# A change to a kernel

A Trainium2 kernel in raw Bass. Each change is traced through the code before it is run; then its result is given, and at the end why.

## The inputs

The reference program's inputs, by name, type and shape:

~~~text
x: float32 [3125, 64]
src: int32 [53125]
dst: int32 [53125]
edge_attr_8: float32 [53125, 8]
L0_gnn_Wq: float32 [64, 64]
L0_gnn_bq: float32 [64]
L0_gnn_Wk: float32 [64, 64]
L0_gnn_bk: float32 [64]
L0_gnn_Wv: float32 [64, 64]
L0_gnn_bv: float32 [64]
L0_gnn_Wo: float32 [64, 64]
L0_gnn_bo: float32 [64]
L1_gnn_W_P_w: float32 [64, 128]
L1_gnn_W_P_b: float32 [128]
L1_gnn_W_pos: float32 [1, 128]
L1_gnn_qT: float32 [2, 128, 128]
L1_gnn_kT: float32 [2, 128, 128]
L1_gnn_vT: float32 [2, 128, 128]
L1_gnn_ln_scale: float32 [2, 128]
L1_gnn_ln_bias: float32 [2, 128]
L1_gnn_inv_w: float32 [128, 64]
L1_gnn_inv_b: float32 [64]
~~~

## The kernel

This version passes the check below. Parts that the changes do not touch are left out, as marked.

~~~python
import itertools
from contextlib import ExitStack
import concourse.bass as bass
from concourse import mybir
P = 128
N = 3125
E = 53125
D0, H0 = 64, 8
DM, H1 = 128, 4
LAYERS = 2
NB = -(-N // P)
NPAD = NB * P
TG = 4
SLOTS = 4
RING = 10
HI = 32
W0P = 2 + H0
VW0 = 96
PB = 512 // VW0
NP = -(-NB // PB)
BIG = 1.0e38
CB = 4
EC = -(-E // P)
TAIL = E - (EC - 1) * P
EG = 4
NEG = EC // EG
QUAD = 4
SIZES = [1, 3] + [QUAD] * 24 + [3, 1]
ENDS = list(itertools.accumulate(SIZES))
NQ = len(SIZES)
T = 440
NG = T // TG
BC = 8
FAR = -1000
CLAMPED = "the vector engine clamps the block numbers to the last block"
PC = EC // 4
STEPS = 3
CG = EC // EG
INV = 2
# ... lines 40 to 45 stand in the diff
FIRST = [OWN[C - 1]] + OWN[:C - 1]
assert (2 + AHEAD) * EG * P // 2 <= (NP - 1) * T
assert NB % CB == 1 and N % P and ENDS[-1] == NEG and NPAD - N < P
assert T * P + P > E + NB * (P - 1) and T % BC == 0 and BC % TG == 0
assert EC % 4 == 0 and PC % EG == 0 and T * (LOW - 1) < 1 << 24 and NPAD * P < LOW * LOW and T <= 512
def turned_groups(g):
    per, first = 4 * (2 * NB + 1) // STEPS // 4, 4 * NG // 4
    at = lambda n: min(CG, max(0, (n - per) * CG // (first - per - 3)))
    return range(at(g), at(g + 1))
assert turned_groups(NG - 4).stop == CG and 4 <= INV * EG // 2
assert all(m // (PC // EG) < (g + 1) * STEPS // (2 * NB + 1) for g in range(NG) for m in turned_groups(g))
def build(nc, x, src, dst, edge_attr, wq, bq, wk, bk, wv, bv, wo, bo, wp, wpb, wpos, qT, kT, vT,
          ln_scale, ln_bias, inv_w, inv_b, out):
    f32, i32, f16, bf16 = mybir.dt.float32, mybir.dt.int32, mybir.dt.float16, mybir.dt.bfloat16
    ALU = mybir.AluOpType
    ACT = mybir.ActivationFunctionType
    AX = mybir.AxisListType
    ds = bass.ds
    ctx = ExitStack()
    with ctx:
        def sb(name, shape, dt=f32):
            return ctx.enter_context(nc.sbuf_tensor(name, shape, dt))
        def dram(name, shape, dt=f32):
            return nc.dram_tensor(name, shape, dt, kind="Internal").ap()
        def sem(name):
            return ctx.enter_context(nc.semaphore(name))
        def sems(name, n):
            return [sem(f"{name}{k}") for k in range(n)]
        sorted_d = dram("sorted_d", [P * T, W0P])
        segT0_d = dram("segT0_d", [T, P], bf16)
        segT1_d = dram("segT1_d", [T, P], bf16)
        kv0_d = dram("kv0_d", [NPAD, 2 * D0])
        kv1_d = [dram(f"kv1_{l}_d", [NPAD, 2 * DM]) for l in range(LAYERS)]
        ident = sb("ident", [P, P])
        ident16 = sb("ident16", [P, P], f16)
        ones_below = sb("ones_below", [P, 2 * P])
        ones, below = ones_below[:, 0:P], ones_below[:, P:2 * P]
        above = sb("above", [P, P])
        after = sb("after", [P, P])
# ... lines 85 to 88 left out
        S0 = sb("S0", [P, T, W0P])
        rows0 = sb("rows0", [P, EC], i32)
# ... lines 91 to 93 left out
        tiles = sb("tiles", [P, T], i32)
        blk0, off0, blk1 = tiles[0:1, :], tiles[32:33, :], tiles[64:65, :]
        span0 = sb("span0", [1, HI], i32)
        lane1 = sb("lane1", [P, EC], f16)
        low1 = sb("low1", [P, EC], f16)
        high1 = sb("high1", [P, EC], f16)
        back1 = sb("back1", [P, EC])
        S1 = sb("S1", [P, T, 2], i32)
        seg1 = gate0[:, 0:T]
        arena = sb("arena", [P, T * D0 + 256])
        work = sb("work", [P, 5632])
        def taker(tensor, taken):
            at = [taken]
            def take(*shape, dt=f32):
# ... lines 108 to 110 left out
                words = size if dt in (f32, i32) else -(-size // 2)
# ... lines 112 to 122 left out
        src1, dst1 = take(EC, dt=i32), take(EC, dt=i32)
        digit_i = take(EC, dt=i32)
        khi, klo = take(EC, dt=f16), take(EC, dt=f16)
        keyc = take(EC)
        A16 = take(2, EG, HI, dt=f16)
        B16 = take(2, EG, P, dt=f16)
        AT = take(2, EG, P)[0:HI]
        diag = take(2 * EG, P, dt=f16)
        zeros16 = take(P, dt=f16)
        Hs = take(2, P + 2)[0:HI]
# ... lines 133 to 136 left out
        lane_i = take(QUAD * EG, dt=i32)
        cnt, incl, seed = take(P)[0:HI], take(P)[0:HI], take(P)[0:HI]
        look = take(4)[0:HI]
        per_lane = take(QUAD * EG)
        tiles_i = take(2, dt=i32)[0:HI, 0:1]
        tiles_f, ends0 = (take(1)[0:HI] for _ in range(2))
        ge0_all = take(T)
        ge0, klo_f = ge0_all[0:HI], ge0_all[:, 0:EC]
# ... lines 145 to 149 left out
        high16 = take(AHEAD, EG, HI, dt=f16)
        attr = work[:, P:P + EC * H0].rearrange("p (a b) -> p a b", a=EC)
        kvst = attr.rearrange("p a b -> p (a b)")[:, 0:NB * 2 * D0].rearrange("p (a b) -> p a b", a=NB)
# ... lines 153 to 155 left out
        blk_f = take(EC, dt=f16)
        tot1, cnt1, end1, base1, ge1 = take(NB), take(NB), take(NB), take(NB), take(T)[0:NB]
        cnt1_i = take(NB, dt=i32)
        sel1, endp1 = take(NB)[0:NB], take(2)[0:NB, 0:1]
        word_i = take(EC, dt=i32)
        A1 = take(NB, EC, dt=f16)
        M1 = take(NB, PC)
        place1 = take(EC, dt=i32)
        place_f = take(EC)
        ones1 = take(PC)
        digit1 = take(PC, dt=i32)
# ... lines 167 to 217 left out
        iota_t = chunks[:, NB * D0:NB * D0 + T]
# ... lines 219 to 230 left out
        banks = [PS[:, n * 512:(n + 1) * 512] for n in range(8)]
# ... lines 232 to 235 left out
        s_ends = sem("s_ends")
        s_attr = sem("s_attr")
        s_v = sem("s_v")
        s_key = sem("s_key")
# ... lines 240 to 244 left out
        s_tiles = sem("s_tiles")
        s_starts = sem("s_starts")
        s_seed = sem("s_seed")
        s_look0 = sem("s_look0")
        s_ge0 = sem("s_ge0")
        s_blk0 = sem("s_blk0")
        s_span = sem("s_span")
# ... lines 252 to 260 left out
        s_pay = sem("s_pay")
        s_paya = sem("s_paya")
        s_sc0 = sem("s_sc0")
        s_pat = sem("s_pat")
        s_fill = sem("s_fill")
# ... lines 266 to 328 left out
        s_clear = sem("s_clear")
        s_dist1 = sem("s_dist1")
        s_R1 = sem("s_R1")
        s_RT1 = sem("s_RT1")
        s_qe1 = sem("s_qe1")
        s_prod1 = sem("s_prod1")
        s_red1 = sem("s_red1")
        s_clip1 = sem("s_clip1")
        s_exp1 = sem("s_exp1")
        s_vw1 = sem("s_vw1")
        s_sum1 = sem("s_sum1")
        s_num = sem("s_num")
        s_var1 = sem("s_var1")
        s_std1 = sem("s_std1")
        s_y = sem("s_y")
        s_yT = sem("s_yT")
        s_fin = sem("s_fin")
        s_add = sem("s_add")
        s_kv0 = sems("s_kv0_", SLOTS)
        s_kv1 = sems("s_kv1_", RING)
        s_segb0 = sems("s_segb0_", 4)
        s_segb1 = sems("s_segb1_", 4)
        vcount = [0]
        def vstep(ins):
            vcount[0] += 1
            ins.then_inc(s_v, 1)
            nc.vector.wait_ge(s_v, vcount[0])
        def vlag(ins):
            vcount[0] += 1
            ins.then_inc(s_v, 1)
            nc.vector.wait_ge(s_v, vcount[0] - 1)
        def since(eng, semaphore, value):
            if value > 0:
                eng.wait_ge(semaphore, value)
        H = banks[0][0:HI, 0:P]
        KEYS = [banks[2 + n][:, 0:2 * P] for n in range(2)]
        LOOK = [banks[4 + n][:, 0:2 * (P + 2)].rearrange("p (j e) -> p j e", j=2) for n in range(2)]
# ... lines 366 to 372 stand in the diff
            most = (EC - 1) * P
            sp.wait_ge(s_tail, 1)
            for to, at in ((src1, src), (dst1, dst)):
                sp.dma_start(to[:, 0:EC - 1], at[0:most].rearrange("(p t) -> p t", p=P)).then_inc(s_ends, 16)
                sp.dma_start(to[0:TAIL, EC - 1:EC], at[most:E].rearrange("(p t) -> p t", t=1)
                             ).then_inc(s_ends, 16)
            load_x(sp)
            sp.dma_start(attr[:, 0:EC - 1, :], edge_attr[0:most].rearrange("(p t) h -> p t h", p=P)
                         ).then_inc(s_attr, 16)
            sp.dma_start(attr[0:TAIL, EC - 1, :], edge_attr[most:E]).then_inc(s_attr, 16)
            load_weights(sp)
            sp.wait_ge(s_pat, 1)
            sp.dma_start(sorted_d.rearrange("(p t) w -> p t w", p=P), S0[:, :, :]).then_inc(s_fill, 16)
        def sorted_sync(sp):
            sp.wait_ge(s_sc0, 16 * EC)
            sp.wait_ge(s_tab0, 16 * C)
            rows = sorted_d.rearrange("(p t) w -> p t w", p=P)
            sp.dma_start(S0[:, 0:HEAD * TG, :], rows[:, 0:HEAD * TG, :]).then_inc(s_head, 16)
            sp.dma_start(S0[:, HEAD * TG:T, :], rows[:, HEAD * TG:T, :]).then_inc(s_S, 16)
        iota_h = iota16[:, 0:HI].unsqueeze(1).to_broadcast([P, EG, HI])
        iota_l = iota16[:, :].unsqueeze(1).to_broadcast([P, EG, P])
        def highs(to, g):
            cols = slice(g * EG, g * EG + EG)
            return nc.vector.tensor_tensor(to, iota_h, khi[:, cols].unsqueeze(2).to_broadcast([P, EG, HI]),
                                           ALU.is_equal)
        def lows(to, g):
            cols = slice(g * EG, g * EG + EG)
            return nc.vector.tensor_tensor(to, iota_l, klo[:, cols].unsqueeze(2).to_broadcast([P, EG, P]),
                                           ALU.is_equal)
        def onehots(g, b):
            highs(A16[:, b, :, :], g)
            lows(B16[:, b, :, :], g).then_inc(s_oh, 1)
        def keys_vector(dve):
            dve.wait_ge(s_ends, 64)
            vstep(nc.vector.tensor_scalar(digit_i, dst1, 7, None, ALU.logical_shift_right))
            vstep(nc.vector.tensor_copy(khi, digit_i))
            vstep(nc.vector.tensor_scalar(digit_i, dst1, P - 1, None, ALU.bitwise_and))
# ... lines 410 to 420 stand in the diff
                done = highs(high16[:, g % AHEAD, :, :], g)
# ... lines 422 to 428 stand in the diff
            nc.vector.tensor_tensor(seed, incl, cnt, ALU.subtract).then_inc(s_seed, 1)
            vstep(nc.vector.tensor_scalar(tiles_i, incl[:, P - 1:P], float(P - 1), None, ALU.add))
            vstep(nc.vector.tensor_scalar(tiles_i, tiles_i, 7, None, ALU.logical_shift_right))
            nc.vector.tensor_copy(tiles_f, tiles_i).then_inc(s_tiles, 1)
            onehots(0, 0)
            dve.wait_ge(s_tiles, 1)
            for n in range(2):
                nc.vector.tensor_scalar(Hs[:, n, P:P + 1], tiles_f, 1.0, None, ALU.max)
# ... lines 437 to 448 stand in the diff
                    dve.wait_ge(s_h, g * (EG // 2) + 1)
                    since(dve, s_first, g * (EG // 2))
                    onehots(g + 1, 1 - b)
                for j in range(EG):
                    c = g * EG + j
                    u, k = c // 2, c % 2
                    if k == 0:
                        since(dve, s_first, u - 1)
                        dve.wait_ge(s_bc, u + 1)
                    nc.vector.scalar_tensor_tensor(
                        scr[:, u % 2, k, 0:(k + 1) * P], KEYS[u % 2][:, 0:(k + 1) * P], keyc[:, c:c + 1],
                        ones_below[:, (1 - k) * P:2 * P], ALU.is_equal, ALU.mult,
                        accum_out=rank[:, s, j:j + 1])
                    if k == 0:
                        dve.wait_ge(s_look, u + 1)
                    nc.vector.scalar_tensor_tensor(
                        scr2[:, u % 2, k, :], LOOK[u % 2][:, k, 0:P], 1.0, B16[:, b, j, :], ALU.mult, ALU.mult,
                        accum_out=first[:, s, j:j + 1])
                    if k == 1:
                        nc.vector.tensor_copy(more[:, q % 2, s * EG + j - 1:s * EG + j + 1, :],
                                              LOOK[u % 2][:, :, P:P + 2]).then_inc(s_first, 1)
                if g + 1 == ENDS[q]:
                    rows_vector(dve, q)
        def rows_vector(dve, q):
            n, last = SIZES[q] * EG, ENDS[q] * EG
            counts, starts = more[:, q % 2, 0:n, 0], more[:, q % 2, 0:n, 1]
            at, share, ln, ov, recip = place[:, 0:n], ratio[:, 0:n], lane[:, 0:n], over[:, 0:n], per_lane[:, 0:n]
            dve.wait_ge(s_first, last // 2)
            vstep(nc.vector.tensor_tensor(at, rank.rearrange("p a b -> p (a b)")[:, 0:n],
                                          first.rearrange("p a b -> p (a b)")[:, 0:n], ALU.add))
            vstep(nc.vector.reciprocal(recip, counts))
            vstep(nc.vector.scalar_tensor_tensor(share, at, 0.5, recip, ALU.add, ALU.mult))
            vstep(nc.vector.tensor_copy(lane_i[:, 0:n], share))
            vstep(nc.vector.tensor_copy(ln, lane_i[:, 0:n]))
            vstep(nc.vector.tensor_tensor(ov, ln, share, ALU.is_gt))
            vstep(nc.vector.tensor_tensor(ln, ln, ov, ALU.subtract))
# ... lines 485 to 487 left out
            nc.vector.tensor_tensor(rows0[:, last - n:last], ln, at, ALU.add).then_inc(s_row, 1)
            dve.wait_ge(s_row, q + 1)
        def tables0_vector(dve):
            dve.wait_ge(s_blk0, 1)
            vstep(nc.vector.tensor_scalar(blk_bc, BLOCKS0, float(NB - 1), None, ALU.min))
            nc.vector.tensor_copy(blk0, blk_bc[0:1, :])
            for k in range(NP - 1):
                done = nc.vector.tensor_scalar(step0[:, k, :], blk_bc[32:33, :], float(PB * (k + 1)), float(512 - PB * VW0),
                                               ALU.is_ge, ALU.mult)
            vstep(done)
            for k in range(1, NP - 1):
                vstep(nc.vector.tensor_tensor(step0[:, 0, :], step0[:, 0, :], step0[:, k, :], ALU.add))
            vstep(nc.vector.scalar_tensor_tensor(off0, blk_bc[32:33, :], float(VW0), step0[:, 0, :], ALU.mult,
                                                 ALU.add))
            nc.vector.tensor_copy(span0[:, :], SPAN).then_inc(s_span, 1)
            vstep(nc.vector.tensor_scalar(blk_bc, blk_bc, float(P), 1.0, ALU.mult, ALU.add))
        def sort_tensor(pe):
            nc.tensor.matmul(H, zeros16[:, 0:HI], zeros16, start=True, stop=True, skip_group_check=True)
            def count(high, low):
                return nc.tensor.matmul(H, high, low, start=False, stop=True, skip_group_check=True)
            for g in range(NEG):
                pe.wait_ge(s_oh, g + 1)
                k = g // 3
                if g % 3 == 2:
                    pe.wait_ge(s_low, k + 1)
                for j in range(EG):
                    done = count(high16[:, g % AHEAD, j, :],
                                 near16[:, k % 2, j, :] if g % 3 == 2 else low16[:, g % AHEAD, j, :])
                done.then_inc(s_ohu, 1)
            pe.wait_ge(s_seed, 1)
            nc.tensor.matmul(H, ident[0:HI, 0:HI], seed, start=True, stop=True,
                             skip_group_check=True).then_inc(s_h, 1)
            pe.wait_ge(s_tiles, 1)
            nc.tensor.matmul(STARTS, above[0:HI, 0:HI], tiles_f, start=True, stop=True).then_inc(s_starts, 1)
            def transposes(g, b):
                pe.wait_ge(s_oh, NEG + g + 1)
                since(pe, s_ats, g)
# ... lines 525 to 538 stand in the diff
                    n = u % 2
                    pe.wait_ge(s_hs, u + 1)
                    count(A16[:, b, 2 * k, :], B16[:, b, 2 * k, :])
                    count(A16[:, b, 2 * k + 1, :], B16[:, b, 2 * k + 1, :]).then_inc(s_h, 1)
                    pe.wait_ge(s_diag, u + 1)
                    since(pe, s_first, u - 1)
                    at = (2 * u) % (2 * EG)
                    nc.tensor.matmul(KEYS[n], ones16[:, :], diag[:, at:at + 2, :].rearrange("p a e -> p (a e)"),
                                     start=True, stop=True).then_inc(s_bc, 1)
                    for j in range(2):
                        done = nc.tensor.matmul(LOOK[n][:, j, :], AT[:, b, 2 * k + j, :], Hs[:, n, :],
                                                start=True, stop=True)
# ... lines 551 to 562 stand in the diff
                since(act, s_ohu, 3 * (k - 1))
                for j in range(EG):
                    c = (3 * k + 2) * EG + j
                    done = nc.scalar.activation(near16[:, k % 2, j, :], iota16[:, :], ACT.Abs, scale=-1.0,
                                                bias=klo_f[:, c:c + 1])
                done.then_inc(s_far, 1)
                act.wait_ge(s_far, k + 1)
                nc.scalar.activation(near16[:, k % 2, :, :], near16[:, k % 2, :, :], ACT.Relu, scale=-1.0,
                                     bias=ones[:, 0:1]).then_inc(s_low, 1)
        def sort_scalar(act):
            act.wait_ge(s_key, 1)
            def diagonals(u):
                for c in (2 * u, 2 * u + 1):
                    done = nc.scalar.activation(diag[:, c % (2 * EG), :], ident16[:, :], ACT.Copy,
                                                scale=keyc[:, c:c + 1])
                done.then_inc(s_diag, 1)
            def transposed(g, b):
                act.wait_ge(s_at, g + 1)
                nc.scalar.copy(AT[:, b, :, :], ATP).then_inc(s_ats, 1)
            def table(n, slot):
                act.wait_ge(s_h, n)
                nc.scalar.copy(Hs[:, slot, 0:P], H).then_inc(s_hs, 1)
            for u in range(EG // 2):
                diagonals(u)
            table(1, 0)
            transposed(0, 0)
            for g in range(NEG):
                for k in range(EG // 2):
                    u = g * (EG // 2) + k
                    if u + 1 < EC // 2:
                        since(act, s_look, u)
                        table(u + 2, (u + 1) % 2)
                    if g + 1 < NEG:
                        since(act, s_bc, u - 1)
                        diagonals(u + EG // 2)
                if g + 1 < NEG:
                    transposed(g + 1, 1 - g % 2)
        def scatter0_gpsimd(gp, q):
            gp.wait_ge(s_row, q + 1)
            for c in range((ENDS[q] - SIZES[q]) * EG, ENDS[q] * EG):
                n = P if c < EC - 1 else TAIL
                gp.indirect_dma_start(
                    out=sorted_d, out_offset=bass.IndirectOffsetOnAxis(ap=rows0[0:n, c:c + 1], axis=0),
                    in_=S0[0:n, c, :], in_offset=None).then_inc(s_sc0, 16)
        def scatters_gpsimd(gp):
            gp.wait_ge(s_fill, 16)
            gp.wait_ge(s_pay, 1)
            gp.wait_ge(s_paya, 1)
            for q in range(NQ):
                scatter0_gpsimd(gp, q)
        def group_vector(dve):
            vstep(nc.vector.tensor_scalar(word_i, src1, 7, None, ALU.logical_shift_right))
            vstep(nc.vector.tensor_copy(blk_f, word_i))
            vstep(nc.vector.tensor_scalar(word_i, src1, P - 1, None, ALU.bitwise_and))
            vstep(nc.vector.scalar_tensor_tensor(place_f, dst1, float(P), word_i, ALU.mult, ALU.add))
            vstep(nc.vector.tensor_scalar(back1[:, :], src1, float(NPAD), None, ALU.is_lt))
            vstep(nc.vector.scalar_tensor_tensor(place1, place_f, 1.0, back1[:, :], ALU.add, ALU.mult))
            vstep(nc.vector.tensor_scalar(word_i, place1, LOW - 1, None, ALU.bitwise_and))
            vstep(nc.vector.tensor_copy(low1[:, :], word_i))
            vstep(nc.vector.tensor_scalar(word_i, place1, LOW.bit_length() - 1, None, ALU.logical_shift_right))
            vstep(nc.vector.tensor_copy(high1[:, :], word_i))
            nc.vector.memset(ones1, 1.0)
            for b in range(NB):
                done = nc.vector.tensor_scalar(A1[:, b, :], blk_f, float(b), None, ALU.is_equal, ALU.add,
                                               accum_out=tot1[:, b:b + 1])
            done.then_inc(s_tot1, 1)
            dve.wait_ge(s_cnt1, 1)
            vstep(nc.vector.tensor_scalar(cnt1_i, COUNTS, float(P - 1), None, ALU.add))
            vstep(nc.vector.tensor_scalar(cnt1_i, cnt1_i, 7, None, ALU.logical_shift_right))
            vstep(nc.vector.tensor_copy(cnt1, cnt1_i))
            vstep(nc.vector.tensor_tensor_scan(end1, ones[:, 0:NB], cnt1, 0.0, ALU.mult, ALU.add))
            vstep(nc.vector.tensor_tensor(base1, end1, cnt1, ALU.subtract))
            vstep(nc.vector.scalar_tensor_tensor(base1, base1, float(P), BEFORE, ALU.mult, ALU.add))
            vstep(nc.vector.tensor_scalar(base1, base1, -1.0, None, ALU.add))
            vstep(nc.vector.scalar_tensor_tensor(sel1, end1[0:NB, :], 1.0, ident[0:NB, 0:NB], ALU.mult,
                                                 ALU.mult, accum_out=endp1))
            nc.vector.tensor_scalar(ge1, iota_t[0:NB, :], endp1, None, ALU.is_ge).then_inc(s_ge1, 1)
            dve.wait_ge(s_blk1, 1)
            vstep(nc.vector.tensor_scalar(blk1, BLOCKS1[64:65, :], float(NB - 1), None, ALU.min))
        def group_step(dve, k, n):
            cols = slice(k * PC, (k + 1) * PC)
            if n < NB:
                if n == 0:
                    since(dve, s_row1, k)
                    if k == 0:
                        dve.wait_ge(s_tot1, 1)
                nc.vector.tensor_tensor_scan(M1[:, n, :], ones1, A1[:, n, cols], base1[:, n:n + 1],
                                             ALU.mult, ALU.add).then_inc(s_scan1, 1)
            elif n < 2 * NB:
                b = n - NB
                if b == 0:
# ... lines 654 to 674 left out
        def stairs_scalar(act, m):
            act.wait_ge(s_row1, m * EG // PC + 1)
            since(act, s_turn1, m - INV + 1)
            for j in range(EG):
                c = m * EG + j
                done = nc.scalar.activation(stairs[:, m % INV, j, :], iota_t, ACT.Sign, bias=back1[:, c:c + 1])
            done.then_inc(s_stair, 1)
        STAIRS = [banks[2 + n][:, 0:T] for n in range(2)]
        def turn_tensor(pe, m):
# ... lines 684 to 686 left out
            for j in range(EG):
                c = m * EG + j
                for n in range(2):
                    done = nc.tensor.matmul(STAIRS[n], lanes[:, s + n, j, :], stairs[:, m % INV, j, :], start=c == 0,
                                            stop=c == EC - 1)
            done.then_inc(s_turn1, 1)
        def turned_vector(dve):
            dve.wait_ge(s_turn1, CG)
            sums, words = turned[0:2], turned[2:4]
            word, none, word_n = sums[0], words[0], words[1].bitcast(i32)
# ... lines 697 to 707 left out
            vstep(nc.vector.tensor_scalar(S1[:, :, 0:1], word_n.unsqueeze(2), P - 1, None, ALU.bitwise_and))
            vstep(nc.vector.tensor_tensor(S1[:, :, 0:1], S1[:, :, 0:1], none.unsqueeze(2), ALU.add))
            nc.vector.tensor_scalar(S1[:, :, 1:2], word_n.unsqueeze(2), 7, None,
# ... lines 711 to 714 left out
        def group_tensor(pe):
            pe.wait_ge(s_tot1, 1)
            nc.tensor.matmul(COUNTS, ones, tot1, start=True, stop=True)
            nc.tensor.matmul(BEFORE, above[:, :], tot1, start=True, stop=True).then_inc(s_cnt1, 1)
            pe.wait_ge(s_ge1, 1)
            nc.tensor.matmul(BLOCKS1, ones[0:NB, :], ge1, start=True, stop=True).then_inc(s_blk1, 1)
# ... lines 721 to 726 left out
        def constants_gpsimd(gp):
            kw = dict(allow_small_or_imprecise_dtypes=True)
            nc.gpsimd.memset(src1[:, EC - 1:EC], NPAD)
            nc.gpsimd.memset(dst1[:, EC - 1:EC], NPAD).then_inc(s_tail, 1)
# ... lines 731 to 734 left out
            nc.gpsimd.iota(iota_t, [[1, T]], base=0, channel_multiplier=0, **kw).then_inc(s_const, 1)
            nc.gpsimd.memset(eps[:, :], 1e-6).then_inc(s_zero, 1)
            gstep(nc.gpsimd.memset(S0[:, :, :], 0.0))
            nc.gpsimd.memset(S0[:, :, 0:1], float(FAR)).then_inc(s_pat, 1)
        def constants_vector(dve):
            nc.vector.memset(ones, 1.0)
# ... lines 741 to 743 left out
            nc.vector.tensor_scalar(ident[:, :], diff, 0.0, None, ALU.is_equal)
# ... lines 745 to 777 left out
            sp.dma_start(xs[:, 0:NB - 1, :], x[0:full].rearrange("(b p) c -> p b c", p=P)).then_inc(s_x, 16)
            sp.dma_start(xs[0:N - full, NB - 1, :], x[full:N]).then_inc(s_x, 16)
        def norm_vector(dve, n, dev_h, dev_sq):
            if n == 0:
                vstep(nc.vector.memset(hT[D0:D0 + 2, :], 1.0))
            vstep(nc.vector.tensor_reduce(mean[:, :], xs[:, :, :], AX.X, ALU.add))
            vstep(nc.vector.tensor_scalar(mean[:, :], mean[:, :], 1.0 / D0, None, ALU.mult))
            vstep(nc.vector.tensor_tensor(dev_h, xs[:, :, :],
                                          mean[:, :].unsqueeze(2).to_broadcast([P, NB, D0]), ALU.subtract))
            vstep(nc.vector.tensor_tensor(dev_sq, dev_h, dev_h, ALU.mult))
            vstep(nc.vector.tensor_reduce(var[:, :], dev_sq, AX.X, ALU.add))
            nc.vector.tensor_scalar(var[:, :], var[:, :], 1.0 / D0, 1e-5, ALU.mult, ALU.add).then_inc(s_var, 1)
            dve.wait_ge(s_std, n + 1)
            vstep(nc.vector.reciprocal(var[:, :], var[:, :]))
            vstep(nc.vector.tensor_tensor(dev_h, dev_h,
                                          var[:, :].unsqueeze(2).to_broadcast([P, NB, D0]), ALU.mult))
            nc.vector.tensor_scalar(dev_h, dev_h, 0.0, None, ALU.max).then_inc(s_hn, 1)
        def norm_scalar(act, n):
            act.wait_ge(s_var, n + 1)
            nc.scalar.activation(var[:, :], var[:, :], ACT.Sqrt).then_inc(s_std, 1)
        def turned_scalar(act, n):
            for c, own in OWN:
                act.wait_ge(s_tp, n * C + c + 1)
                nc.scalar.copy(hT[0:D0, c * CB * P:(own[-1] + 1) * P],
                               banks[c][0:D0, 0:len(own) * P]).then_inc(s_ts, 1)
        def turned_tensor(pe, n, rows_h):
            pe.wait_ge(s_hn, n + 1)
            for c, own in OWN:
                for b in own:
                    done = nc.tensor.transpose(banks[c][0:D0, (b % CB) * P:(b % CB + 1) * P], rows_h[:, b, :],
                                               ident[:, :])
                done.then_inc(s_tp, 1)
            pe.wait_ge(s_ts, (n + 1) * C)
        def project0_tensor(pe):
            pe.wait_ge(s_w, wcount[0])
            for b in range(NB):
                since(pe, s_pjs, b - 3)
                nc.tensor.matmul(banks[b % 4][:, 0:3 * D0], hT[0:D0 + 1, b * P:(b + 1) * P], W0[:, :], start=True,
                                 stop=True).then_inc(s_pj, 1)
        def project0_scalar(act):
            for b in range(NB):
                act.wait_ge(s_pj, b + 1)
                nc.scalar.copy(q0[:, b, :], banks[b % 4][:, 0:D0])
                nc.scalar.copy(kvst[:, b, :], banks[b % 4][:, D0:3 * D0]).then_inc(s_pjs, 1)
        def tables0_sync(sp):
            for c, own in OWN:
                sp.wait_ge(s_pjs, own[-1] + 1)
                sp.dma_start(kv0_d[own[0] * P:(own[-1] + 1) * P].rearrange("(b p) c -> p b c", p=P),
                             kvst[:, own[0]:own[-1] + 1, :]).then_inc(s_tab0, 16)
        def gather0_gpsimd(gp):
            gp.wait_ge(s_tab0, 16 * C)
            gp.wait_ge(s_head, 16)
            for g in range(NG):
                if g == HEAD:
                    gp.wait_ge(s_S, 16)
                since(gp, s_prod0, g - SLOTS + 1)
                since(gp, s_vc, g - SLOTS + 1)
                for j in range(TG):
                    t = g * TG + j
                    gp.indirect_dma_start(
                        out=kv_near[:, g % SLOTS, j, :], out_offset=None, in_=kv0_d,
                        in_offset=bass.IndirectOffsetOnAxis(ap=S0[:, t, 1:2].bitcast(i32), axis=0)
                    ).then_inc(s_kv0[g % SLOTS], 16)
        def seg0_vector(dve):
            dve.wait_ge(s_head, 16)
            dve.wait_ge(s_S, 16)
            nodes = S0[:, :, 0:1].rearrange("p t w -> p (t w)")
            nc.vector.tensor_tensor(seg0[:, :], nodes, blk_bc, ALU.subtract).then_inc(s_seg0, 1)
            dve.wait_ge(s_seg0, 1)
            vstep(nc.vector.tensor_tensor(gate0[:, 1:T], nodes[:, 1:T], nodes[:, 0:T - 1], ALU.is_equal))
            nc.vector.memset(gate0[:, 0:1], -BIG)
            nc.vector.memset(gate0[:, T:T + 1], -BIG)
            nc.vector.tensor_scalar(gate0[:, 1:T], gate0[:, 1:T], 2 * BIG, -BIG, ALU.mult, ALU.add).then_inc(s_gate, 1)
            dve.wait_ge(s_t0, 1)
            nc.vector.tensor_copy(segT, banks[7][0:T // 4, :].rearrange("p (a e) -> p a e", a=4)).then_inc(s_t0s, 1)
        def seg_tensor(pe, seg, ready, turned):
            pe.wait_ge(ready, 1)
            n = T // 4
            for a in range(4):
                done = nc.tensor.transpose(banks[7][0:n, a * P:(a + 1) * P], seg[:, a * n:(a + 1) * n],
                                           ident[:, :])
# ... lines 859 to 868 left out
        def a_vector(dve):
# ... lines 870 to 877 left out
            dve.wait_ge(s_span, 1)
            load_spans()
            for g in range(NG):
# ... lines 881 to 894 left out
                at = S0[:, g * TG:(g + 1) * TG, 2:W0P]
# ... lines 896 to 923 left out
        def a_scalar(act):
            for g in range(NG):
                act.wait_ge(s_kv0[g % SLOTS], 16 * TG * (g // SLOTS + 1))
                nc.scalar.copy(values[:, g * TG:(g + 1) * TG, :], kv_near[:, g % SLOTS, :, D0:2 * D0]).then_inc(s_vc, 1)
                for m in turned_groups(g):
                    stairs_scalar(act, m)
        LGT = S0[:, :, 2:W0P].rearrange("p t h -> p h t")
# ... lines 931 to 942 left out
        def max_vector(dve):
# ... lines 944 to 948 left out
            nodes = S0[:, :, 0:1].rearrange("p t w -> p w t")
# ... lines 950 to 961 left out
            nc.vector.tensor_copy(whole_h, whole.unsqueeze(1).to_broadcast([P, H0, NB]))
# ... lines 963 to 965 left out
            nc.vector.tensor_copy(meets_h, meets.unsqueeze(1).to_broadcast([P, H0, NB])).then_inc(s_link, 1)
# ... lines 967 to 997 left out
        def max_tensor(pe):
# ... lines 999 to 1001 left out
            def turn(bank, pair):
                for n, rows_h in enumerate(pair):
                    flat = rows_h[:, 0:H0, :].rearrange("p h b -> p (h b)")
                    for k in range(2):
                        done = nc.tensor.transpose(bank[0:CH, (n * 2 + k) * P:(n * 2 + k + 1) * P],
                                                   flat[:, k * CH:(k + 1) * CH], ident[:, :])
# ... lines 1008 to 1012 left out
            for k in range(2):
                for a in range(2):
                    done = nc.tensor.transpose(banks[5][:, (k * 2 + a) * CH:(k * 2 + a + 1) * CH], carry[:, k, a, :],
                                               ident[0:CH, 0:CH])
            done.then_inc(s_carries, 1)
        def max_scalar(act):
            for n in range(2):
                act.wait_ge(s_turn, n + 1)
                nc.scalar.copy(lines[:, 2 * n:2 * n + 2, :, :],
# ... lines 1022 to 1024 left out
            at = S0[:, :, 2:W0P]
            nc.scalar.activation(at, at, ACT.Exp).then_inc(s_ex, 1)
            act.wait_ge(s_ex, 1)
        def b_vector(dve):
            dve.wait_ge(s_ex, 1)
            vstep(nc.vector.memset(vw0[:, :, :, D0 + H0:VW0], 0.0))
            for g in range(NG):
# ... lines 1032 to 1038 left out
                nc.vector.tensor_tensor(
                    vw0[:, g % 2, :, 0:D0].rearrange("p j (h d) -> p j h d", h=H0),
                    values[:, g * TG:(g + 1) * TG, :].rearrange("p j (h d) -> p j h d", h=H0),
                    S0[:, g * TG:(g + 1) * TG, 2:W0P].unsqueeze(3).to_broadcast([P, TG, H0, D0 // H0]),
                    ALU.mult).then_inc(s_vw0, 1)
        def b_scalar(act):
            for g in range(NG):
                since(act, s_sum0, g - 1)
                nc.scalar.copy(vw0[:, g % 2, :, D0:D0 + H0], S0[:, g * TG:(g + 1) * TG, 2:W0P]).then_inc(s_wb, 1)
# ... lines 1048 to 1060 left out
        def out0_vector(dve):
# ... lines 1062 to 1067 left out
            for sums, lo, hi in PARTS:
                done = nc.vector.tensor_tensor(
                    hs[:, lo:hi, :].rearrange("p b (h d) -> p b h d", h=H0),
                    sums[:, :, 0:D0].rearrange("p b (h d) -> p b h d", h=H0),
                    rden[:, lo:hi, :].unsqueeze(3).to_broadcast([P, hi - lo, H0, D0 // H0]), ALU.mult)
# ... lines 1073 to 1079 left out
        def ones_gpsimd(gp):
            gp.wait_ge(s_shift, 1)
# ... lines 1082 to 1134 left out
        def project1_scalar(act, l, c, own):
            for b in own:
                n = l * NB + b
                act.wait_ge(s_pq, n + 1)
                nc.scalar.copy(qkv[:, b, :], banks[6 + n % 2][:, 0:3 * DM]).then_inc(s_qkv, 1)
        def embed_scalar(act):
            for c, own in OWN:
# ... lines 1142 to 1145 left out
                nc.scalar.copy(embT[:, c % 2, 0:w], banks[c % 2][:, 0:w]).then_inc(s_eTs, 1)
# ... lines 1147 to 1162 left out
        def gather1_gpsimd(gp, l):
            if l == 0:
                gp.wait_ge(s_S1, 1)
            gp.wait_ge(s_tab1, 16 * C * (l + 1))
            for g in range(NG):
                n = l * NG + g
                s = n % RING
                since(gp, s_vw1, n - RING + 1)
                for j in range(TG):
                    t = g * TG + j
                    gp.indirect_dma_start(
                        out=ring[s][:, j, :], out_offset=None, in_=kv1_d[l],
                        in_offset=bass.IndirectOffsetOnAxis(ap=S1[:, t, 1:2], axis=0)).then_inc(s_kv1[s], 16)
        def c_vector(dve, l):
# ... lines 1177 to 1201 left out
            def weigh(g):
# ... lines 1203 to 1206 left out
                nc.vector.tensor_tensor(
                    vw[:, n % 3, :, :].rearrange("p j (h d) -> p j h d", h=H1),
                    ring[s][:, :, DM:2 * DM].rearrange("p j (h d) -> p j h d", h=H1),
                    wts[:, n % 3, :, :].unsqueeze(3).to_broadcast([P, TG, H1, DM // H1]),
# ... lines 1211 to 1221 left out
        def c_scalar(act, l):
            def one_hot(g):
# ... lines 1224 to 1232 left out
                nc.scalar.activation(R[:, s, :, :], R[:, s, :, :], ACT.Relu, scale=-1.0,
                                     bias=ones[:, 0:1]).then_inc(s_R1, 1)
# ... lines 1235 to 1280 left out
        def post_vector(dve, l):
            last = l == LAYERS - 1
            def residual(i, c, own):
                lo, hi = own[0], own[-1] + 1
                nc.vector.tensor_tensor(
                    res[:, lo:hi, :].rearrange("p b (h d) -> p b h d", h=H1),
                    NUM[:, lo:hi, :].rearrange("p b (h d) -> p b h d", h=H1),
                    rden1_h[:, lo:hi, :].unsqueeze(3).to_broadcast([P, hi - lo, H1, DM // H1]),
# ... lines 1289 to 1318 left out
            if not last:
                for c, own in OWN:
# ... lines 1321 to 1323 left out
                    vstep(nc.vector.tensor_tensor(emb[:, lo:hi, :], res[:, lo:hi, :],
                                                  lns_bc[:, :].unsqueeze(1).to_broadcast(to), ALU.mult))
                    vstep(nc.vector.tensor_tensor(emb[:, lo:hi, :], emb[:, lo:hi, :],
                                                  lnb_bc[:, :].unsqueeze(1).to_broadcast(to), ALU.add))
        def post_scalar(act, l):
# ... lines 1329 to 1333 left out
            def features(i, c, own):
# ... lines 1335 to 1346 left out
                if l < LAYERS - 1:
                    before = sum(len(FIRST[m][1]) for m in range(i))
                    for m, b in enumerate(own):
                        n = (l + 1) * NB + before + m
                        act.wait_ge(s_pq, n + 1)
                        nc.scalar.copy(qkv[:, b, :], banks[6 + n % 2][:, 0:3 * DM]).then_inc(s_qkv, 1)
# ... lines 1353 to 1356 left out
        def post_tensor(pe, l):
            def turn(i, c, own):
                pe.wait_ge(s_y, l * C + i + 1)
                for b in own:
                    done = nc.tensor.transpose(banks[c][:, (b % CB) * P:(b % CB + 1) * P], res[:, b, :],
                                               ident[:, :])
# ... lines 1363 to 1372 left out
                                         W1[:, l + 1, :, :].rearrange("p a n -> p (a n)"), start=True,
                                         stop=True).then_inc(s_pq, 1)
                else:
                    since(pe, s_add, i - 1)
                    for b in own:
                        done = nc.tensor.matmul(banks[6 + i % 2][:, (b % CB) * D0:(b % CB + 1) * D0],
                                                embT[:, i % 2, (b % CB) * P:(b % CB + 1) * P], invw[:, :],
                                                start=True, stop=True)
                    done.then_inc(s_fin, 1)
            for i in range(C + 1):
                if i < C:
                    turn(i, *FIRST[i])
                if i > 0:
                    project(i - 1, *FIRST[i - 1])
        block = ctx.enter_context(nc.Block())
        @block.sync
        def _(sp):
            loads_sync(sp)
            tables0_sync(sp)
            sorted_sync(sp)
            seg0_sync(sp)
            spread0_sync(sp)
            tables1_sync(sp, 0)
            seg1_sync(sp)
            spread1_sync(sp, 0, range(T // BC))
            spread1_sync(sp, 1, range(4))
            tables1_sync(sp, 1)
            spread1_sync(sp, 1, range(4, T // BC))
            for i, (c, own) in enumerate(FIRST):
                sp.wait_ge(s_add, i + 1)
                lo, hi = own[0] * P, min((own[-1] + 1) * P, N)
                if hi % P:
                    sp.dma_start(out[lo:hi], xs[0:hi - lo, own[0], :]).then_inc(s_out, 16)
                else:
                    sp.dma_start(out[lo:hi].rearrange("(b p) c -> p b c", p=P),
                                 xs[:, own[0]:own[-1] + 1, :]).then_inc(s_out, 16)
            sp.wait_ge(s_out, 16 * C)
# ... lines 1410 to 1415 stand in the diff
            for l in range(LAYERS):
                gather1_gpsimd(gp, l)
        @block.vector
        def _(dve):
            constants_vector(dve)
            keys_vector(dve)
            sort_vector(dve)
            dve.wait_ge(s_x, 32)
            norm_vector(dve, 0, hs_early, sq_early)
            group_vector(dve)
            seg0_vector(dve)
            a_vector(dve)
            max_vector(dve)
            b_vector(dve)
            out0_vector(dve)
            norm_vector(dve, 1, hs, sq)
            dve.wait_ge(s_w, wcount[0])
            nc.vector.tensor_tensor(xs[:, :, :], xs[:, :, :], invb[:, :].unsqueeze(1).to_broadcast([P, NB, D0]),
                                    ALU.add).then_inc(s_xb, 1)
            embed_vector(dve)
            seg1_vector(dve)
            for l in range(LAYERS):
                clear_vector(dve, l)
                c_vector(dve, l)
                dve.wait_ge(s_xb, 1)
                post_vector(dve, l)
# ... lines 1442 to 1448 stand in the diff
            project0_scalar(act)
            a_scalar(act)
            max_scalar(act)
            b_scalar(act)
            turned_scalar(act, 1)
            norm_scalar(act, 1)
            turned_scalar(act, 2)
            embed_scalar(act)
            for l in range(LAYERS):
                c_scalar(act, l)
                post_scalar(act, l)
        @block.tensor
        def _(pe):
            pe.wait_ge(s_mask, 1)
            pe.wait_ge(s_zero, 2)
            sort_tensor(pe)
            turned_tensor(pe, 0, hs_early)
            project0_tensor(pe)
            pe.wait_ge(s_pjs, NB)
            group_tensor(pe)
            seg_tensor(pe, seg0, s_seg0, s_t0)
            a_tensor(pe)
            max_tensor(pe)
            b_tensor(pe)
            turned_tensor(pe, 1, hs)
            out_tensor(pe)
            turned_tensor(pe, 2, hs)
            embed_tensor(pe)
            pe.wait_ge(s_qkv, NB)
            seg_tensor(pe, seg1, s_seg1, s_t1)
            for l in range(LAYERS):
                c_tensor(pe, l)
                post_tensor(pe, l)
_INS = ['x', 'src', 'dst', 'edge_attr_8', 'L0_gnn_Wq', 'L0_gnn_bq', 'L0_gnn_Wk', 'L0_gnn_bk', 'L0_gnn_Wv',
        'L0_gnn_bv', 'L0_gnn_Wo', 'L0_gnn_bo', 'L1_gnn_W_P_w', 'L1_gnn_W_P_b', 'L1_gnn_W_pos',
        'L1_gnn_qT', 'L1_gnn_kT', 'L1_gnn_vT', 'L1_gnn_ln_scale', 'L1_gnn_ln_bias', 'L1_gnn_inv_w',
# ... lines 1485 to 1501 left out
~~~

## The check

Each version is built for the chip and then run in the instruction-level simulator with its race detector on. The run must end, and the outputs must be finite and agree with the reference within bounds. A version can fail by a data race, a semaphore race, a deadlock, NaN or inf, wrong values, a read of memory that it has not written, or a refusal by the build. The simulator fills memory that was never written with NaN and refuses most reads of bytes that still belong to an earlier tile.

## Change 1, to the kernel above

~~~diff
--- before.py
+++ after.py
@@ -40,6 +40,7 @@
 FREE = 68
 HEAD = 8
 AHEAD = 4
+LATE = 10
 LOW = 2048
 C = -(-NB // CB)
 OWN = [(c, range(c * CB, min(c * CB + CB, NB))) for c in range(C)]
@@ -366,7 +367,7 @@
         ATP = banks[6].bitcast(f16)[0:HI, 0:EG * P].rearrange("p (j e) -> p j e", j=EG)
         STARTS = banks[7][0:HI, 0:1]
         BLOCKS0 = banks[7][:, 0:T]
-        SPAN = banks[6][0:1, 0:HI]
+        SPAN = banks[7][0:1, 480:480 + HI]
         COUNTS, BEFORE = banks[7][:, 0:NB], banks[7][:, 32:32 + NB]
         BLOCKS1 = banks[7][:, 0:T]
         def loads_sync(sp):
@@ -410,11 +411,14 @@
             vstep(nc.vector.tensor_copy(klo, digit_i))
             nc.vector.tensor_copy(klo_f, digit_i)
             nc.vector.tensor_scalar(keyc, dst1, -2048.0, None, ALU.add).then_inc(s_key, 1)
-        def payload_vector(dve):
-            dve.wait_ge(s_key, 1)
-            dve.wait_ge(s_fill, 16)
-            nc.vector.tensor_scalar(S0[:, 0:EC, 0:1], dst1.unsqueeze(2), 1.0, None, ALU.add)
-            nc.vector.tensor_copy(S0[:, 0:EC, 1:2].bitcast(i32), src1.unsqueeze(2)).then_inc(s_pay, 1)
+        def payload_gpsimd(gp):
+            gp.wait_ge(s_ends, 64)
+            gp.wait_ge(s_attr, 32)
+            gp.wait_ge(s_fill, 16)
+            nc.gpsimd.tensor_scalar(S0[:, 0:EC, 0:1], dst1.unsqueeze(2), 1.0, None, ALU.add)
+            nc.gpsimd.tensor_copy(S0[:, 0:EC, 1:2].bitcast(i32), src1.unsqueeze(2)).then_inc(s_pay, 1)
+            nc.gpsimd.tensor_copy(S0[:, 0:EC - 1, 2:W0P], attr[:, 0:EC - 1, :])
+            nc.gpsimd.tensor_copy(S0[0:TAIL, EC - 1, 2:W0P], attr[0:TAIL, EC - 1, :]).then_inc(s_paya, 1)
         def sort_vector(dve):
             for g in range(NEG):
                 since(dve, s_ohu, g - AHEAD + 1)
@@ -422,7 +426,6 @@
                 if g % 3 < 2:
                     done = lows(low16[:, g % AHEAD, :, :], g)
                 done.then_inc(s_oh, 1)
-            payload_vector(dve)
             dve.wait_ge(s_ohu, NEG)
             vstep(nc.vector.tensor_copy(cnt, H))
             vstep(nc.vector.tensor_tensor_scan(incl, ones[0:HI, :], cnt, 0.0, ALU.mult, ALU.add))
@@ -437,12 +440,14 @@
             dve.wait_ge(s_starts, 1)
             for n in range(2):
                 nc.vector.tensor_copy(Hs[:, n, P + 1:P + 2], STARTS)
-            vstep(nc.vector.tensor_copy(look[:, 1:2], STARTS))
-            nc.vector.tensor_tensor(ends0, look[:, 1:2], tiles_f, ALU.add).then_inc(s_look0, 1)
-            dve.wait_ge(s_look0, 1)
-            nc.vector.tensor_scalar(ge0, iota_t[0:HI, :], ends0, None, ALU.is_ge).then_inc(s_ge0, 1)
-            tables0_vector(dve)
+            nc.vector.tensor_copy(look[:, 1:2], STARTS).then_inc(s_look0, 1)
             for g in range(NEG):
+                if g == LATE:
+                    dve.wait_ge(s_look0, 1)
+                    vstep(nc.vector.tensor_tensor(ends0, look[:, 1:2], tiles_f, ALU.add))
+                    nc.vector.tensor_scalar(ge0, iota_t[0:HI, :], ends0, None, ALU.is_ge).then_inc(s_ge0, 1)
+                if g == LATE + 2:
+                    tables0_vector(dve)
                 q = next(n for n, end in enumerate(ENDS) if g < end)
                 b, s = g % 2, g - ENDS[q] + SIZES[q]
                 if g + 1 < NEG:
@@ -525,14 +530,14 @@
                 for j in range(EG):
                     done = nc.tensor.transpose(ATP[:, j, :], A16[:, b, j, :], ident16[:, :])
                 done.then_inc(s_at, 1)
-            pe.wait_ge(s_look0, 1)
-            nc.tensor.matmul(SPAN, look[:, 1:2], ident[0:HI, 0:HI], start=True, stop=True)
-            pe.wait_ge(s_ge0, 1)
-            nc.tensor.matmul(BLOCKS0, ones[0:HI, :], ge0, start=True, stop=True).then_inc(s_blk0, 1)
-            pe.wait_ge(s_span, 1)
             transposes(0, 0)
             for g in range(NEG):
                 b = g % 2
+                if g == LATE + 1:
+                    pe.wait_ge(s_look0, 1)
+                    nc.tensor.matmul(SPAN, look[:, 1:2], ident[0:HI, 0:HI], start=True, stop=True)
+                    pe.wait_ge(s_ge0, 1)
+                    nc.tensor.matmul(BLOCKS0, ones[0:HI, :], ge0, start=True, stop=True).then_inc(s_blk0, 1)
                 pe.wait_ge(s_ats, g + 1)
                 for k in range(EG // 2):
                     u = g * (EG // 2) + k
@@ -551,12 +556,6 @@
                     done.then_inc(s_look, 1)
                     if g + 1 < NEG and k == 0:
                         transposes(g + 1, 1 - b)
-        def payload_scalar(act):
-            act.wait_ge(s_attr, 32)
-            act.wait_ge(s_fill, 16)
-            nc.scalar.copy(S0[:, 0:EC - 1, 2:W0P], attr[:, 0:EC - 1, :])
-            nc.scalar.copy(S0[0:TAIL, EC - 1, 2:W0P], attr[0:TAIL, EC - 1, :]).then_inc(s_paya, 1)
-            act.wait_ge(s_paya, 1)
         def lows_scalar(act):
             act.wait_ge(s_key, 1)
             for k in range(NEG // 3):
@@ -1410,6 +1409,7 @@
         @block.gpsimd
         def _(gp):
             constants_gpsimd(gp)
+            payload_gpsimd(gp)
             scatters_gpsimd(gp)
             gather0_gpsimd(gp)
             ones_gpsimd(gp)
@@ -1442,7 +1442,6 @@
         @block.scalar
         def _(act):
             lows_scalar(act)
-            payload_scalar(act)
             sort_scalar(act)
             norm_scalar(act, 0)
             turned_scalar(act, 0)
~~~

### Trace

1. The hunks, in order.
 - `LATE = 10` is added; the loop runs over NEG = 416/4 = 104 groups.
 - SPAN moves from bank 6 to bank 7, row 0, columns 480..511.
 - `payload_vector` (DVE) becomes `payload_gpsimd`. It reads dst1, src1 and attr, writes S0, and increments s_pay and s_paya.
 - The call in `sort_vector` goes.
 - `ends0`, `ge0` and `tables0_vector` move into the DVE loop at g = 10 and g = 12; s_look0 now follows the copy to `look`.
 - The SPAN and BLOCKS0 matmuls move into the PE loop at g = 11; `pe.wait_ge(s_span, 1)` goes.
 - `payload_scalar` goes, with its waits on s_attr, s_fill and s_paya on ScalarE, and its call.
 - GpSimd calls the payload between its constants and its scatters.

2. PSUM bank 7. STARTS is column 0 on 32 rows, BLOCKS0 columns 0..439, SPAN columns 480..511 on row 0: 32 fp32 values ending at 512, inside one bank. Does BLOCKS0's `start=True` harm SPAN? By the Trainium skill's PSUM page, `first_mm` clears the bits of the bank in its quadrants and leaves the data. Neither group accumulates further, so SPAN survives.

3. Do two engines meet in bank 7? The DVE reads STARTS three times; the last is `nc.vector.tensor_copy(look[:, 1:2], STARTS).then_inc(s_look0, 1)`. The PE waits on s_look0 before SPAN. The DVE next reads the bank after `dve.wait_ge(s_blk0, 1)`, raised by BLOCKS0, which is issued after SPAN on the same in-order matmul queue. The printed PE loop writes banks 0, 2 to 5 and 6 meanwhile. `turned_tensor` uses C = 7 banks, 0..6. `group_tensor` writes bank 7 after s_tot1, which the DVE raises after its table step. Ordered.

4. The removed `pe.wait_ge(s_span, 1)` kept bank 6 free of ATP while SPAN was read. With SPAN in bank 7 that need is gone, and bank 6 is still paced by `since(pe, s_ats, g)`.

5. Does the new placement deadlock? At g = 10 the DVE waits for s_look0 (already raised), then raises s_ge0, before the rest of its g = 10 iteration. The PE at g = 11 waits for s_look0 and s_ge0, both raised by a DVE that only needs PE progress through group 9 and the earlier transposes. At g = 12 the DVE waits for s_blk0, which the PE raises at the top of its g = 11. No cycle; g = 0..9 and 13..103 are untouched.

6. Operands of the moved table step. `ge0` shares words with `klo_f`, read by `lows_scalar`; the DVE passed `s_ohu >= NEG` earlier, which needs every s_low, so those reads are over. `look` and `ends0` are separate takes. `blk_bc` and `step0` have hidden definitions, so an overlay on loop scratch cannot be checked. The assert `(2 + AHEAD) * EG * P // 2 <= (NP - 1) * T` is 1536 <= 1760, which fits an overlay with low16 and near16, finished by s_ohu. Nothing printed breaks here.

7. Legality of the payload on GpSimd: dst1, src1, attr and S0 are SBUF tensors, and no PSUM is touched. `s_ends >= 64` covers the four loads, `s_attr >= 32` both attribute loads, `s_fill >= 16` the DMA that reads S0. The two memset tails of src1 and dst1 precede on s_tail. First reads are of written bytes.

8. Consumers of S0: `scatters_gpsimd` waits on s_fill, s_pay and s_paya before the indirect DMAs. s_pay sits on the second instruction and s_paya on the fourth of one FIFO. Each core serves its own 16 partitions in every one of these instructions, so the s_pay and s_paya waits cover the earlier writes on the same cores. The scatter path closes.

9. Now the other side: who overwrites what the payload reads? `kvst = attr.rearrange("p a b -> p (a b)")[:, 0:NB * 2 * D0]` covers words 0..3199 of attr's 3328. `project0_scalar` writes it: `nc.scalar.copy(kvst[:, b, :], banks[b % 4][:, D0:3 * D0])`. For b = 0 that is attr words 0..127, edge columns 0..15; for b = 24 words 3072..3199. In the old code the reads were on ScalarE, closed by `act.wait_ge(s_paya, 1)` ahead of this write. Both are removed.

10. Is there another path from the GpSimd copies to that write? Backward from `project0_scalar`: it waits on s_pj, from `project0_tensor`, which waits on s_w and s_pjs. Before that `turned_tensor` waits on s_hn and s_ts. s_hn comes from `norm_vector` on the DVE, which waits on s_x and s_std and runs after `sort_vector`. The printed DVE sort waits are s_ohu, s_tiles, s_starts, s_look0, s_blk0, s_h, s_first, s_bc, s_look and s_row, with s_v steps. Their printed increments are on the PE or the DVE. None comes from the GpSimd payload.

11. Could s_w carry it? Most of `load_weights` is hidden, but it is called on the sync queue before `sp.wait_ge(s_pat, 1)` and before the fill DMA. The payload waits on s_fill, so a wait there for s_paya would deadlock. On GpSimd, the only code after the payload is the scatters and gathers, whose s_sc0 is waited on in `sorted_sync`, after `tables0_sync` has already read kvst. On ScalarE the calls before `project0_scalar` are `lows_scalar`, `sort_scalar`, `norm_scalar(act, 0)` and `turned_scalar(act, 0)`, and none waits on s_pay or s_paya. The edge is missing.

12. Does timing hide it? The 104-group sort loop lasts longer than the copies in all likelihood, so values may well come out right. A race detector asks for an order, and the GpSimd read of attr and the ScalarE write of kvst have none. s_row reaches the scatters from the DVE, but that is the wrong direction.

13. Remaining: src1 and dst1 are also read on GpSimd without an edge toward later arena writers, whose addresses are hidden; this adds risk of the same kind.

14. Weighing: bank 7, the loop placement and the operands close. The unordered pair, the payload's read of attr against the kvst copy, holds for every schedule and comes before any output. The forecast is a data race; its main uncertainty is whether an unprinted line restores the edge.

Verdict before the run: it fails with a data race (chance of passing: 14 in 100).

### Result

The version failed with a data race.

~~~text
RaceCondition: Single-core race (core 0)
READ(arena) without proper synchronization with prior op WRITE(arena) which is DVE instruction #198, but this READ is only synchronized with DVE instructions through #197.
Prior Instruction I-6479 : DVE TensorScalarPtr wait:S[s_tiles]>=1 out=[dt.float32@arena_set+23392:[[28416, 32], [1, 1]]] in=[dt.float32@arena_set+25642:[[28416, 32], [1, 1]], 1] op0=AluOpType.max reverse0=False op1=AluOpType.bypass reverse1=False apply_transpose=False is_tensor_scalar_addr=False is_scalar_tensor_tensor=False is_tensor_tensor_scan=False negate_second_output=False 
Current Instruction I-22839 :  PE Matmult out=[dt.float32@PS_set+2048:[[4096, 128], [1, 130]]] in=[dt.float32@arena_set+23264:[[28416, 32], [1, 130]], dt.float32@arena_set+21664:[[28416, 32], [1, 128]]] start_tensor_calc=True stop_tensor_calc=True tile_size=(32, 128) tile_position=(0, 0) 
~~~

## Trying a fix

DVE #198 is the `max` that fills `Hs[:, 0, P:P+1]`: word 23392 is 23264 + 128. The PE read of 130 words from 23264 is the first LOOK matmul. Its last word on the DVE comes from `transposes(0, 0)`, whose s_oh count stops at `onehots(0, 0)`, #197. s_hs covers only ScalarE's first 128 columns. The change moved `pe.wait_ge(s_look0, 1)` to group 11, after eleven groups of LOOK. A repair needs that wait before the loop; s_look0 follows all four Hs column writes, and group 11 then needs no second wait. The same slip, a dropped wait that ordered more than its own operand, is step 9's s_paya pair: a DVE wait before norm_vector orders attr's overwriting too, through s_hn.

~~~diff
--- before.py
+++ after.py
@@ -531,9 +531,9 @@
                     done = nc.tensor.transpose(ATP[:, j, :], A16[:, b, j, :], ident16[:, :])
                 done.then_inc(s_at, 1)
+            pe.wait_ge(s_look0, 1)
             transposes(0, 0)
             for g in range(NEG):
                 b = g % 2
                 if g == LATE + 1:
-                    pe.wait_ge(s_look0, 1)
                     nc.tensor.matmul(SPAN, look[:, 1:2], ident[0:HI, 0:HI], start=True, stop=True)
                     pe.wait_ge(s_ge0, 1)
@@ -1421,4 +1421,5 @@
             keys_vector(dve)
             sort_vector(dve)
+            dve.wait_ge(s_paya, 1)
             dve.wait_ge(s_x, 32)
             norm_vector(dve, 0, hs_early, sq_early)
~~~

s_look0 needs only s_starts, which the PE raises before its new wait, so no cycle arises, and every Hs column write precedes the first LOOK. The s_paya wait depends on loads and the fill, never on the sort; it reaches `project0_scalar` through s_hn, s_tp, s_ts and s_pj. Writers of src1 and dst1 that the DVE issues after that wait are ordered after the payload's reads as well. The remaining risk is a hidden overlay of blk_bc or step0 on loop scratch, or a left-out reader. Chance of passing: 80 in 100.

The patched version passed the check.

The pass confirms that the moved s_look0 wait closes the reported race; the DVE wait for s_paya was not tested alone, and the patched version was not run on a chip. That wait gives up overlap of the payload with `norm_vector(dve, 0, ...)` and `group_vector`; at the top of `project0_scalar` it would order the same printed pair without holding the DVE before `norm_vector`. The DVE also passes `dve.wait_ge(s_tiles, 1)` before it raises s_look0, but its own copy raises s_tiles and s_starts already depends on it, so no cycle arises.

## Why change 1 failed

The rule is in the Trainium skill's page "Trainium Architecture — The Big Picture": engines run in parallel and synchronize only through semaphores.

In the passing kernel the waits for s_look0, `s_ge0` and `s_span` stood before `transposes(0, 0)`, and each of them ordered every LOOK read after the DVE's one-time Hs column writes. On a chip the hazard is real, as nothing makes the PE wait; whether it strikes was not run.

The trace in hindsight. The trace was right that a data race would come, but by another pair: step 9's attr/kvst instead of Hs. Step 5, "g = 0..9 and 13..103 are untouched", is false: group 0's LOOK matmul lost its s_look0 wait. Step 14, "the loop placement and the operands close", is false for the same read. Step 8, "in every one of these instructions", is false: TAIL = 53125 - 415*128 = 5, so the fourth touches 5 partitions. Step 11, "the only code after the payload is the scatters and gathers", is false: the printed GpSimd block also calls `ones_gpsimd(gp)`, after `gather0_gpsimd(gp)`. Step 13, "without an edge toward later arena writers", is too broad: the scatters wait on s_pay, `sorted_sync` waits on s_sc0 and raises s_head, and `seg0_vector` waits on s_head, so what the DVE writes after that wait is ordered after the payload's reads.

Step 9's pair lacks an order in the printed code, but no message names it, and no run tested it alone. The patched version closes it with `dve.wait_ge(s_paya, 1)` before `norm_vector`, which reaches the kvst copy through s_hn. Steps 6, 11 and 13 rested on left-out lines. The pass shows no fault there in the patched version; it does not show what the failing version would have met.

To carry over. When a wait moves later or goes, list every buffer whose reads or writes after the old place relied on it and are no longer ordered, including columns another engine wrote once before a loop.
